# A change to a kernel

A Trainium2 kernel in raw Bass. Each change is traced through the code before it is run; then its result is given, and at the end why.

## The inputs

The reference program's inputs, by name, type and shape:

~~~text
x: float32 [128, 128, 256]
adj: int32 [128, 128, 128]
L0_gnn_weight: float32 [3, 256, 256]
L0_gnn_w_ih: float32 [768, 256]
L0_gnn_w_hh: float32 [768, 256]
L0_gnn_b_ih: float32 [768]
L0_gnn_b_hh: float32 [768]
L1_gnn_W: float32 [256, 256]
L1_gnn_a: float32 [1, 512]
~~~

## The kernel

This version passes the check below. Parts that the changes do not touch are left out, as marked.

~~~python
from contextlib import ExitStack
import concourse.bass as bass
from concourse import mybir
F32 = mybir.dt.float32
F32R = mybir.dt.float32r
F16 = mybir.dt.float16
I32 = mybir.dt.int32
ALU = mybir.AluOpType
ACT = mybir.ActivationFunctionType
AX_X = mybir.AxisListType.X
AX_XY = mybir.AxisListType.XY
AX_XYZ = mybir.AxisListType.XYZ
P = 128
D = 256
KC = D // P
GROUP = 4
T = GROUP * P
LAYERS = 3
# ... lines 19 to 22 left out
HSCALE = 2048.0
NSCALE = 16.0
VSCALE = 16.0
PSCALE = 16384.0
WTOP = 16384.0
ONE_BIT = 8388609.0
TINY = 1e-20
# ... lines 30 to 107 stand in the diff
    return p * 4 + 2 * a + c + 1
def per_graph(p, a, b):
    return p * 8 + 4 * a + b + 1
def per_gate(p, a, layer, c):
    return p * 12 + 4 * layer + 2 * a + c + 1
def per_later_layer(p, a, layer, c):
    return p * 8 + 4 * (layer - 1) + 2 * a + c + 1
def per_load(p):
    return p * 16 + 16
def wait_reached(engine, semaphore, count):
    if not (isinstance(count, int) and count < 1):
        engine.wait_ge(semaphore, count)
def graph_blocks(nc, x, adj, weight, w_ih, w_hh, b_ih, b_hh, att_w, att_a, out):
    graphs = x.shape[0]
    pairs = graphs // (2 * GROUP)
    assert x.shape[1:] == (P, D) and weight.shape[0] == LAYERS and graphs == pairs * 2 * GROUP
    ctx = ExitStack()
    with ctx:
        def sb(name, shape, dtype):
            return ctx.enter_context(nc.sbuf_tensor(name, shape, dtype))
        def sem(name):
            return ctx.enter_context(nc.semaphore(name))
        ident = sb("ident", [P, P], F32)
        wi_hi = sb("wi_hi", [P, LAYERS, KC, 3 * D], F16)
        wi_lo = sb("wi_lo", [P, LAYERS, KC, 3 * D], F16)
        wh_hi = sb("wh_hi", [P, KC, 3 * D], F16)
        wh_lo = sb("wh_lo", [P, KC, 3 * D], F16)
# ... lines 135 to 146 left out
        quarter, per_d, eps, minus_half = (consts[:, i, :] for i in range(4))
        def both(name, shape, dtype):
            return [sb(f"{name}{a}", shape, dtype) for a in range(2)]
# ... lines 150 to 160 stand in the diff
        def bank(name):
            return ctx.enter_context(nc.psum_tensor(name, [P, 512], F32))
        nb_bank, t_bank = bank("nb_bank"), bank("t_bank")
# ... lines 164 to 167 left out
        x_in_loaded = [sem(f"x_in_loaded{a}") for a in range(2)]
        adj_in_loaded = [sem(f"adj_in_loaded{a}") for a in range(2)]
        relu_gnn_ready, first_h_hi_ready = sem("relu_gnn_ready"), sem("first_h_hi_ready")
        adj_s_ready, first_h_lo_ready = sem("adj_s_ready"), sem("first_h_lo_ready")
# ... lines 172 to 181 stand in the diff
        def dram_group(view, index):
            return view[bass.ds(index, 1)].rearrange("n t b d -> (n t) b d")
        def exists(p):
            return not isinstance(p, int) or 0 <= p < pairs
        def load_gnn(sp, p, a):
            index = sp.snap(p * 2 + a)
            wait_reached(sp, relu_gnn_ready, per_group(p - 1, a))
            sp.dma_start(x_in[a][:], dram_group(x_v, index)).then_inc(x_in_loaded[a], 16)
            wait_reached(sp, adj_s_ready, per_group(p - 1, a))
            sp.dma_start(adj_in[a][:], dram_group(adj_v, index)).then_inc(adj_in_loaded[a], 16)
        def statistics(kind, source):
            for b in range(GROUP):
                last = nc.vector.bn_stats(stats[kind][:, b, :], source[:, b, :])
            last.then_inc(stats_ready[kind], 1)
        def stats_gnn(dve, p, a):
            dve.wait_ge(x_in_loaded[a], per_load(p))
            wait_reached(dve, ln_step["gnn"], (per_group(p, a) - 1) * LN_STEPS)
            statistics("gnn", x_in[a])
            dve.wait_ge(adj_in_loaded[a], per_load(p))
            wait_reached(dve, nb_done, per_gate(p - 1, a, 2, 1))
            nc.vector.tensor_scalar(adj_s[a][:], adj_in[a][:], 0.0, NSCALE / HSCALE, ALU.not_equal,
                                    ALU.mult).then_inc(adj_s_ready, 1)
# ... lines 204 to 211 stand in the diff
            for b in range(GROUP):
# ... lines 213 to 227 stand in the diff
            base = (per_group(p, a) - 1) * LN_STEPS
            st = stats[kind]
            total, gap, m2, gap2, gap2_4, m2_d, var, rstd, scaled, shift, var_eps = ln[kind]
            step = ln_step[kind]
            pool.wait_ge(stats_ready[kind], per_group(p, a))
            wait_reached(pool, last_read, per_group(p, a) - 1)
            nc.gpsimd.tensor_tensor(total, st[:, :, 1], st[:, :, 4], ALU.add).then_inc(step, 1)
# ... lines 235 to 247 left out
            pool.wait_ge(step, base + 8)
            nc.gpsimd.tensor_tensor(rstd, var_eps, minus_half, ALU.pow).then_inc(step, 1)
            pool.wait_ge(step, base + 9)
            nc.gpsimd.tensor_tensor(shift, scaled, rstd, ALU.mult).then_inc(step, 1)
        def products(bank_ap, terms, start=True, stop=True):
            todo = [m for w_hi, w_lo, d_hi, d_lo in terms for m in ((w_hi, d_hi), (w_hi, d_lo), (w_lo, d_hi))]
            for i, (w, d) in enumerate(todo):
# ... lines 255 to 296 stand in the diff
                                    ALU.subtract).then_inc(nb_lo_ready, 1)
        with ExitStack() as setup:
            def tmp(name, shape, dtype=F32):
                return setup.enter_context(nc.sbuf_tensor(name, shape, dtype))
            raw_ih = tmp("raw_ih", [P, GATES, D])
            raw_hh = tmp("raw_hh", [P, GATES, D])
            raw_w = tmp("raw_w", [P, LAYERS, KC, D])
# ... lines 304 to 326 left out
            COLS = (slice(0, 2 * D), slice(2 * D, 3 * D))
# ... lines 328 to 337 left out
            def setup_order(fill, side):
                for n, (what, where, which) in enumerate(fills):
                    fill(n, what, where, which)
                    if n == transposed - 1 and "peaks" in side:
                        side["peaks"]()
                    for stage, *group in SETUP_SIDE.get(n, ()):
                        if stage in side:
                            side[stage](0, *group)
# ... lines 346 to 359 left out
            with nc.Block() as block:
                @block.sync
                def _(sp):
                    ih_v = w_ih.rearrange("(c p) e -> p c e", p=P)
                    for half in range(2):
                        sp.dma_start(raw_ih[:, 3 * half:3 * half + 3], ih_v[:, 3 * half:3 * half + 3]).then_inc(
                            loaded["ih_tail" if half else "ih"], 16)
                    sp.dma_start(raw_w[:], weight.rearrange("l (c p) e -> p l c e", p=P)).then_inc(loaded["w"], 16)
                    sp.dma_start(raw_hh[:], w_hh.rearrange("(c p) e -> p c e", p=P)).then_inc(loaded["hh"], 16)
# ... lines 369 to 374 stand in the diff
                        sp.dma_start(bih[:], b_ih.rearrange("(c p) -> p c", p=P)).then_inc(loaded["bih"], 16)
                        sp.dma_start(bhh[:], b_hh.rearrange("(c p) -> p c", p=P)).then_inc(loaded["bhh"], 16)
                @block.gpsimd
                def _(pool):
                    nc.gpsimd.memset(ident[:], 0.0).then_inc(ident_ready, 1)
                    nc.gpsimd.memset(quarter, 0.25)
                    nc.gpsimd.memset(per_d, 1.0 / D)
# ... lines 382 to 389 left out
                def _(pe):
                    def fill(n, what, where, which):
# ... lines 392 to 415 left out
                        elif what == "att":
                            for j in range(KC):
                                last = nc.tensor.transpose(bank[:, j * P:(j + 1) * P],
                                                           raw_att[:, j, where * P:(where + 1) * P], ident[:])
                        elif what == "col":
                            for i in range(2):
                                for j in range(KC):
                                    last = nc.tensor.matmul(bank[:, i * D:(i + 1) * D],
                                                            att_col[:, i, j:j + 1].broadcast_to([P, P]),
                                                            raw_att[:, j, :], start=(j == 0), stop=(j == KC - 1))
                        else:
                            layer, k = where
                            cols = COLS[which]
                            pe.wait_ge(bank_read, transposed)
                            last = products(bank[:, 0:cols.stop - cols.start],
                                            [(w_hi[:, layer, e, k * P:(k + 1) * P], w_lo[:, layer, e, k * P:(k + 1) * P],
# ... lines 432 to 439 stand in the diff
                        if which[0] == "peak":
                            return
                        if n == transposed + 1:
                            act.wait_ge(scale_step, SCALED)
                        hi, _, scale = split_target(*which)
                        act.wait_ge(bank_full, n + 1)
# ... lines 446 to 452 stand in the diff
                    def peak(i, raw, axis, *whats):
                        for what in whats:
                            dve.wait_ge(loaded[what], 16)
# ... lines 456 to 485 left out
                    def fill(n, *which):
# ... lines 487 to 490 left out
                        hi, lo, scale = split_target(*which)
# ... lines 492 to 495 left out
                        hi = hi.bitcast(F32) if hi.dtype == F32R else hi
                        nc.vector.scalar_tensor_tensor(lo, banks[n % len(banks)][:, 0:lo.shape[-1]], scale, hi,
                                                       ALU.mult, ALU.subtract).then_inc(bank_read, 1)
                    def reduce_peaks():
                        peak(0, raw_ih, AX_XY, "ih", "ih_tail")
                        peak(1, raw_w, AX_XYZ, "w")
                        peak(2, raw_hh, AX_XY, "hh")
                        peak(3, raw_att, AX_XY, "att").then_inc(peaks_ready, 1)
# ... lines 504 to 510 stand in the diff
                    nc.vector.tensor_tensor(b_rz[:], bih[:, 0:4], bhh[:, 0:4], ALU.add).then_inc(bias_step, 1)
                    dve.wait_ge(bias_step, 1)
# ... lines 513 to 518 stand in the diff
        s12 = both("s12", [P, GROUP, 2], F32)
        row_scale = both("row_scale", [P, GROUP], F32)
        relu_att = sb("relu_att", [P, GROUP, D], F32)
        dot_terms = sb("dot_terms", [P, GROUP, 2, D], F32)
        vt_hi = sb("vt_hi", [P, KC, T], F16)
        vt_lo = sb("vt_lo", [P, KC, T], F16)
        hn_b = [sb(f"hn_b{c}", [P, T], F32) for c in range(2)]
# ... lines 526 to 528 left out
        n_out = [sb(f"n_out{c}", [P, T], F32) for c in range(2)]
        diff = [sb(f"diff{c}", [P, T], F32) for c in range(2)]
# ... lines 531 to 541 left out
        def after_gates(p):
            return isinstance(p, int) and p == pairs - 1
        def scores_bank(p, a):
            return hn_bank if after_gates(p) and a == 1 else s_bank
        def gather_bank(p, half):
            return r_bank if after_gates(p) and half == 1 else s_bank
        def attend_bank(p, half):
            return (z_bank, nb_bank)[half] if after_gates(p) else w_bank
# ... lines 550 to 563 stand in the diff
        rn_ready, n_pre_ready, diff_ready, zdiff_ready, h_ready = (sem("rn_ready"), sem("n_pre_ready"),
                                                                   sem("diff_ready"), sem("zdiff_ready"),
                                                                   sem("h_ready"))
        ht_lo_ready = sem("ht_lo_ready")
        u_lo_ready, vt_lo_ready, pt_lo_ready = sem("u_lo_ready"), sem("vt_lo_ready"), sem("pt_lo_ready")
        dots_ready = sem("dots_ready")
# ... lines 570 to 572 left out
        inv_ready, row_scale_ready, out_ready = sem("inv_ready"), sem("row_scale_ready"), sem("out_ready")
# ... lines 574 to 581 left out
        def all_pairs(engine, gate, side):
            for stage, *which in HEAD:
                if stage in side:
                    side[stage](0, *which)
            slots(0, gate, side)
            with engine.Fori(1, pairs - 1) as p:
                slots(p, gate, side)
            slots(pairs - 1, gate, side)
            for stage, *which in TAIL:
                if stage in side:
                    side[stage](pairs - 1, *which)
        with nc.Block() as block:
            @block.sync
            def _(sp):
# ... lines 596 to 622 stand in the diff
            def _(pe):
                def gate(p, a, layer, name, c):
# ... lines 625 to 637 stand in the diff
                        products(hn_bank[:], from_h).then_inc(hn_done, 1)
                    elif name == "r":
                        wait_reached(pe, tanh_r_ready, n - 1)
                        products(r_bank[:], from_h, stop=False)
                        if c == 0:
                            pe.wait_ge(nb_lo_ready, per_gate(p, a, layer, 1))
                        products(r_bank[:], from_nb, start=False).then_inc(r_done, 1)
                    elif name == "in":
                        wait_reached(pe, n_pre_ready, n - 1)
                        products(in_bank[:], from_nb).then_inc(in_done, 1)
                    else:
                        wait_reached(pe, tanh_z_ready, n - 1)
# ... lines 650 to 670 stand in the diff
                        pe.wait_ge(hn_ready, per_gate(p, 1, LAYERS - 1, 1))
                    else:
                        wait_reached(pe, vt_lo_ready, per_chunk(p, a, 0) - 1)
                    for b in range(GROUP):
                        last = nc.tensor.transpose(scores_bank(p, a)[:, b * P:(b + 1) * P],
                                                   s12[a][:, b, 1:2].broadcast_to([P, P]), ident[:])
                    last.then_inc(s2_done, 1)
                def probs_transpose(p, a):
                    pe.wait_ge(prob_ready, per_group(p, a))
                    for b in range(GROUP):
                        last = nc.tensor.transpose(s_bank[:, b * P:(b + 1) * P], prob[:, b, :], ident[:])
                    last.then_inc(probs_t_done, 1)
                def gather(p, a, half):
# ... lines 684 to 692 left out
                    for k in range(KC):
                        for i in range(2):
                            b = 2 * half + i
                            target = gather_bank(p, half)[:, (2 * k + i) * P:(2 * k + i + 1) * P]
                            cols = slice(k * P, (k + 1) * P)
                            last = products(target, [(u_hi[a][:, b, cols], u_lo[a][:, b, cols],
                                                      pt_hi[:, b, :], pt_lo[:, b, :])])
                    last.then_inc(gather_done, 1)
                def attend(p, a, half):
                    n = per_chunk(p, a, half)
                    pe.wait_ge(vt_lo_ready, n)
                    if after_gates(p) and a == 0:
                        pe.wait_ge(tanh_z_ready, per_gate(p, 1, LAYERS - 1, 1))
                        pe.wait_ge(nb_lo_ready, per_gate(p, 1, LAYERS - 1, 1))
                    else:
                        wait_reached(pe, out_ready, n - 2 if after_gates(p) else n - 1)
                    for i in range(2):
                        nodes = slice((2 * half + i) * P, (2 * half + i + 1) * P)
                        last = products(attend_bank(p, half)[:, i * D:(i + 1) * D],
                                        [(vt_hi[:, k, nodes], vt_lo[:, k, nodes], wa_hi[:, k, :], wa_lo[:, k, :])
# ... lines 713 to 719 stand in the diff
            def _(act):
                def gate(p, a, layer, name, c):
                    n = per_gate(p, a, layer, c)
                    if name == "hn":
                        act.wait_ge(hn_done, n)
# ... lines 725 to 727 left out
                    elif name == "r":
                        act.wait_ge(r_done, n)
                        wait_reached(act, rn_ready, n - 2)
                        nc.scalar.activation(tanh_r[c][:], r_bank[:], ACT.Tanh, bias=b_rz[:, c:c + 1],
                                             scale=down_half).then_inc(tanh_r_ready, 1)
                    elif name == "z":
                        act.wait_ge(n_pre_ready, n)
                        wait_reached(act, h_ready, n - 2)
                        nc.scalar.activation(n_out[c][:], n_pre[c][:], ACT.Tanh,
                                             bias=bih[:, 4 + c:5 + c]).then_inc(n_ready, 1)
                        act.wait_ge(z_done, n)
                        wait_reached(act, zdiff_ready, n - 2)
                        nc.scalar.activation(tanh_z[c][:], z_bank[:], ACT.Tanh, bias=b_rz[:, 2 + c:3 + c],
# ... lines 741 to 747 stand in the diff
                    wait_reached(act, dots_ready, per_group(p, a) - 1)
                    act.wait_ge(ln_step["att"], per_group(p, a) * LN_STEPS)
                    norm("att", x_res[a], relu_att, relu_att_ready)
                def split_att(p, a):
# ... lines 752 to 761 stand in the diff
                    for b in range(GROUP):
                        last = nc.scalar.activation(prob[:, b, :], score[:, b, :], ACT.Exp,
                                                    bias=minus_max[:, b:b + 1], accum_out=row_sum[:, b:b + 1])
                    last.then_inc(prob_ready, 1)
                def probs_transpose(p, a):
                    act.wait_ge(probs_t_done, per_group(p, a))
                    wait_reached(act, gather_done, per_chunk(p, a, 0) - 1)
                    nc.scalar.activation(pt_hi[:].rearrange("p b t -> p (b t)"), s_bank[:], ACT.Copy,
                                         scale=PSCALE).then_inc(pt_hi_ready, 1)
                def gather(p, a, half):
                    act.wait_ge(gather_done, per_chunk(p, a, half))
                    wait_reached(act, attend_done, per_chunk(p, a, 0) - 1)
                    nc.scalar.activation(vt_hi[:, :, 2 * P * half:2 * P * (half + 1)],
                                         gather_bank(p, half)[:].rearrange("p (k t) -> p k t", k=KC), ACT.Copy,
# ... lines 776 to 782 stand in the diff
            @block.vector
            def _(dve):
                def gate(p, a, layer, name, c):
                    n = per_gate(p, a, layer, c)
                    if name == "r":
# ... lines 788 to 790 left out
                        nc.vector.scalar_tensor_tensor(n_pre[c][:], tanh_r[c][:], 1.0, hn_b[c][:], ALU.add,
                                                       ALU.mult).then_inc(rn_ready, 1)
                    elif name == "in":
                        dve.wait_ge(rn_ready, n)
                        dve.wait_ge(in_done, n)
                        nc.vector.scalar_tensor_tensor(n_pre[c][:], in_bank[:], down_gate, n_pre[c][:], ALU.mult,
                                                       ALU.add).then_inc(n_pre_ready, 1)
                def update(p, a, layer, c):
# ... lines 799 to 805 stand in the diff
                                                   ALU.mult).then_inc(zdiff_ready, 1)
                    dve.wait_ge(zdiff_ready, n)
                    nc.vector.scalar_tensor_tensor(ht[a][:, c, :], diff[c][:], 0.5, n_out[c][:], ALU.mult,
                                                   ALU.add).then_inc(h_ready, 1)
# ... lines 810 to 825 stand in the diff
                    part = x_res[a][:, :, c * P:(c + 1) * P]
                    nc.vector.tensor_tensor(part, part, t_bank[:].rearrange("p (b t) -> p b t", b=GROUP),
                                            ALU.add).then_inc(x1_ready, 1)
                def split_att(p, a):
                    dve.wait_ge(u_hi_ready, per_group(p, a))
                    wait_reached(dve, gather_done, per_chunk(p, 0, 0) - 1)
                    nc.vector.scalar_tensor_tensor(u_lo[a][:], relu_att[:], HSCALE, u_hi[a][:], ALU.mult,
                                                   ALU.subtract).then_inc(u_lo_ready, 1)
                def dots(p, a, half):
                    for b in (2 * half, 2 * half + 1):
                        for i in range(2):
                            last = nc.vector.tensor_tensor_reduce(dot_terms[:, b, i, :], relu_att[:, b, :],
# ... lines 838 to 841 left out
                def scores(p, a):
# ... lines 843 to 874 left out
                def gather(p, a, half):
                    dve.wait_ge(vt_hi_ready, per_chunk(p, a, half))
                    part = slice(2 * P * half, 2 * P * (half + 1))
                    nc.vector.scalar_tensor_tensor(vt_lo[:, :, part],
                                                   gather_bank(p, half)[:].rearrange("p (k t) -> p k t", k=KC),
                                                   VSCALE / (HSCALE * PSCALE), vt_hi[:, :, part],
                                                   ALU.mult, ALU.subtract).then_inc(vt_lo_ready, 1)
# ... lines 882 to 904 stand in the diff
        "L1_gnn_a"]
def kernel(**inputs):
# ... lines 907 to 920 left out
~~~

## The check

Each version is built for the chip and then run in the instruction-level simulator with its race detector on. The run must end, and the outputs must be finite and agree with the reference within bounds. A version can fail by a data race, a semaphore race, a deadlock, NaN or inf, wrong values, a read of memory that it has not written, or a refusal by the build. The simulator fills memory that was never written with NaN and refuses most reads of bytes that still belong to an earlier tile. The race detector takes semaphore waits and drains, with what follows from them, as order. Queue order serves between TensorE's matmuls and transposes, except in the row-tile case below; on another engine it does not order a compute instruction's write after an earlier compute instruction's read, whatever the distance. It also counts as data races, when nothing orders them, two engines on one PSUM bank and 32-partition quadrant, reads included; two matmuls from different row tiles of one tiling mode into one bank and quadrant; and two Pool instructions in which different Q7 cores both read or both write the same 16 partitions, the cores being counted from each operand's start partition. A wait on an engine's compute instruction covers its earlier compute instructions. Most reads of SBUF or PSUM bytes last written under another tensor's name are refused, padding included.

## Change 1, to the kernel above

~~~diff
--- before.py
+++ after.py
@@ -30,78 +30,72 @@
 STEPS = ("hn0", "r0", "in0", "z0", "hn1", "r1", "in1", "z1")
 SIDE = {
     (0, 0): [("residual", 1, 0, -1), ("update", 1, 2, 1, -1)],
-    (0, 1): [("first_transpose", 1, 0, 0)],
+    (0, 1): [("load_gnn", 0, 1)],
     (0, 2): [("neighbours", 1, 0, 0, 0)],
     (0, 3): [("residual", 1, 1, -1), ("split_att", 0, -1)],
-    (0, 4): [("first_transpose", 1, 1, 0), ("update", 0, 0, 0, 0)],
+    (0, 4): [("update", 0, 0, 0, 0), ("split_state", 0, 1, 0, 0), ("transpose", 0, 1, 0, 0)],
     (0, 5): [("neighbours", 1, 0, 1, 0), ("dots", 0, 0, -1)],
     (0, 6): [("stats_att", 1, -1)],
     (0, 7): [("dots", 0, 1, -1)],
-    (1, 0): [("update", 0, 0, 1, 0)],
-    (1, 1): [("transpose", 0, 1, 0, 0)],
-    (1, 2): [("split_state", 0, 1, 0, 0), ("apply_att", 1, -1)],
-    (1, 3): [("transpose", 0, 1, 1, 0)],
-    (1, 4): [("update", 1, 0, 0, 0), ("neighbours", 0, 1, 0, 0)],
-    (1, 5): [("split_state", 0, 1, 1, 0)],
-    (1, 6): [("neighbours", 0, 1, 1, 0)],
+    (1, 0): [("update", 0, 0, 1, 0), ("split_state", 0, 1, 1, 0), ("transpose", 0, 1, 1, 0)],
+    (1, 2): [("neighbours", 0, 1, 0, 0), ("apply_att", 1, -1), ("load_gnn", 1, 1)],
+    (1, 4): [("update", 1, 0, 0, 0), ("split_state", 1, 1, 0, 0), ("transpose", 1, 1, 0, 0)],
+    (1, 5): [("neighbours", 0, 1, 1, 0)],
     (1, 7): [("split_att", 1, -1)],
-    (2, 0): [("update", 1, 0, 1, 0)],
-    (2, 1): [("transpose", 1, 1, 0, 0), ("scores", 0, -1)],
-    (2, 2): [("split_state", 1, 1, 0, 0)],
+    (2, 0): [("update", 1, 0, 1, 0), ("split_state", 1, 1, 1, 0), ("transpose", 1, 1, 1, 0)],
+    (2, 1): [("scores", 0, -1)],
+    (2, 2): [("neighbours", 1, 1, 0, 0)],
     (2, 3): [("softmax", 0, -1)],
-    (2, 4): [("update", 0, 1, 0, 0), ("split_state", 1, 1, 1, 0), ("neighbours", 1, 1, 0, 0)],
-    (2, 5): [("transpose", 1, 1, 1, 0)],
+    (2, 4): [("update", 0, 1, 0, 0), ("split_state", 0, 2, 0, 0), ("transpose", 0, 2, 0, 0)],
+    (2, 5): [("neighbours", 1, 1, 1, 0)],
     (2, 6): [("probs_transpose", 0, -1)],
-    (2, 7): [("neighbours", 1, 1, 1, 0)],
-    (3, 0): [("update", 0, 1, 1, 0)],
-    (3, 1): [("transpose", 0, 2, 0, 0), ("gather", 0, 0, -1)],
-    (3, 2): [("split_state", 0, 2, 0, 0), ("dots", 1, 0, -1)],
-    (3, 3): [("transpose", 0, 2, 1, 0), ("gather", 0, 1, -1)],
-    (3, 4): [("update", 1, 1, 0, 0), ("neighbours", 0, 2, 0, 0), ("dots", 1, 1, -1)],
-    (3, 5): [("split_state", 0, 2, 1, 0), ("attend", 0, 0, -1)],
-    (3, 6): [("neighbours", 0, 2, 1, 0)],
+    (3, 0): [("update", 0, 1, 1, 0), ("split_state", 0, 2, 1, 0), ("transpose", 0, 2, 1, 0)],
+    (3, 1): [("gather", 0, 0, -1)],
+    (3, 2): [("neighbours", 0, 2, 0, 0), ("dots", 1, 0, -1)],
+    (3, 3): [("gather", 0, 1, -1)],
+    (3, 4): [("update", 1, 1, 0, 0), ("split_state", 1, 2, 0, 0), ("transpose", 1, 2, 0, 0), ("dots", 1, 1, -1)],
+    (3, 5): [("attend", 0, 0, -1), ("neighbours", 0, 2, 1, 0)],
     (3, 7): [("attend", 0, 1, -1)],
-    (4, 0): [("update", 1, 1, 1, 0), ("scores", 1, -1)],
-    (4, 1): [("transpose", 1, 2, 0, 0)],
-    (4, 2): [("split_state", 1, 2, 0, 0), ("softmax", 1, -1)],
-    (4, 3): [("transpose", 1, 2, 1, 0), ("stats_gnn", 0, 1)],
-    (4, 4): [("update", 0, 2, 0, 0), ("neighbours", 1, 2, 0, 0)],
-    (4, 5): [("probs_transpose", 1, -1), ("split_state", 1, 2, 1, 0), ("apply_gnn", 0, 1)],
-    (4, 6): [("neighbours", 1, 2, 1, 0), ("split_gnn", 0, 1)],
+    (4, 0): [("update", 1, 1, 1, 0), ("split_state", 1, 2, 1, 0), ("transpose", 1, 2, 1, 0), ("scores", 1, -1),
+             ("load_att", 0, 0), ("store", 0, -1)],
+    (4, 2): [("neighbours", 1, 2, 0, 0), ("softmax", 1, -1)],
+    (4, 3): [("stats_gnn", 0, 1)],
+    (4, 4): [("update", 0, 2, 0, 0)],
+    (4, 5): [("probs_transpose", 1, -1), ("apply_gnn", 0, 1), ("neighbours", 1, 2, 1, 0)],
+    (4, 6): [("split_gnn", 0, 1), ("first_transpose", 0, 0, 1), ("first_transpose", 0, 1, 1)],
     (4, 7): [("gather", 1, 0, -1)],
     (5, 0): [("residual", 0, 0, 0), ("update", 0, 2, 1, 0)],
-    (5, 1): [("first_transpose", 0, 0, 1), ("gather", 1, 1, -1)],
+    (5, 1): [("gather", 1, 1, -1)],
     (5, 2): [("attend", 1, 0, -1), ("neighbours", 0, 0, 0, 1), ("stats_gnn", 1, 1)],
-    (5, 3): [("residual", 0, 1, 0), ("attend", 1, 1, -1)],
-    (5, 4): [("first_transpose", 0, 1, 1), ("update", 1, 2, 0, 0)],
+    (5, 3): [("residual", 0, 1, 0), ("attend", 1, 1, -1), ("load_att", 1, 0), ("store", 1, -1)],
+    (5, 4): [("update", 1, 2, 0, 0)],
     (5, 5): [("neighbours", 0, 0, 1, 1), ("stats_att", 0, 0)],
     (5, 6): [("apply_gnn", 1, 1)],
-    (5, 7): [("split_gnn", 1, 1), ("apply_att", 0, 0)],
+    (5, 7): [("split_gnn", 1, 1), ("first_transpose", 1, 0, 1), ("first_transpose", 1, 1, 1), ("apply_att", 0, 0)],
 }
 SETUP_SIDE = {
     9: [("stats_gnn", 0)],
     14: [("apply_gnn", 0)],
-    18: [("split_gnn", 0)],
+    18: [("split_gnn", 0), ("first_transpose", 0, 0), ("first_transpose", 0, 1)],
     20: [("stats_gnn", 1)],
-    23: [("first_transpose", 0, 0)],
     24: [("neighbours", 0, 0)],
-    26: [("first_transpose", 0, 1)],
     28: [("neighbours", 0, 1)],
 }
-HEAD = [("apply_gnn", 1), ("split_gnn", 1)]
+HEAD = [("load_att", 0), ("load_att", 1), ("apply_gnn", 1), ("split_gnn", 1), ("first_transpose", 1, 0),
+        ("first_transpose", 1, 1)]
 LAST_SLOT_SIDE = {
     (5, 0): [("residual", 0, 0, 0), ("update", 0, 2, 1, 0)],
     (5, 1): [("gather", 1, 1, -1), ("attend", 1, 0, -1)],
     (5, 2): [("residual", 0, 1, 0), ("stats_att", 0, 0)],
-    (5, 3): [("attend", 1, 1, -1)],
+    (5, 3): [("attend", 1, 1, -1), ("load_att", 1, 0), ("store", 1, -1)],
     (5, 4): [("update", 1, 2, 0, 0), ("apply_att", 0, 0)],
     (5, 5): [("split_att", 0, 0)],
 }
 TAIL = [("update", 1, 2, 1), ("residual", 1, 0), ("residual", 1, 1), ("stats_att", 1), ("dots", 0, 0),
         ("dots", 0, 1), ("scores", 0), ("apply_att", 1), ("split_att", 1), ("softmax", 0), ("dots", 1, 0),
         ("dots", 1, 1), ("probs_transpose", 0), ("scores", 1), ("gather", 0, 0), ("gather", 0, 1),
-        ("softmax", 1), ("attend", 0, 0), ("probs_transpose", 1), ("attend", 0, 1), ("gather", 1, 0),
-        ("gather", 1, 1), ("attend", 1, 0), ("attend", 1, 1)]
+        ("softmax", 1), ("attend", 0, 0), ("probs_transpose", 1), ("attend", 0, 1), ("store", 0), ("gather", 1, 0),
+        ("gather", 1, 1), ("attend", 1, 0), ("attend", 1, 1), ("store", 1)]
 def per_group(p, a):
     return p * 2 + a + 1
 def per_chunk(p, a, c):
@@ -150,11 +144,9 @@
         x_in = both("x_in", [P, GROUP, D], F32)
         adj_in = both("adj_in", [P, GROUP, P], I32)
         adj_s = both("adj_s", [P, GROUP, P], F16)
-        h_hi = both("h_hi", [P, KC, GROUP, P], F16)
-        h_lo = both("h_lo", [P, KC, GROUP, P], F16)
+        h_s = both("h_s", [P, KC, 2, GROUP, P], F16)
         ht = both("ht", [P, KC, T], F32)
-        ht_hi = [both(f"ht_hi{q}_", [P, KC, T], F16) for q in range(2)]
-        ht_lo = [both(f"ht_lo{q}_", [P, KC, T], F16) for q in range(2)]
+        ht_s = [both(f"ht_s{q}_", [P, KC, 2, T], F16) for q in range(2)]
         nb_hi = both("nb_hi", [P, KC, T], F16)
         nb_lo = both("nb_lo", [P, KC, T], F16)
         relu_gnn = sb("relu_gnn", [P, GROUP, D], F32)
@@ -172,10 +164,9 @@
         stats_ready = {k: sem(f"stats_{k}_ready") for k in KINDS}
         ln_step = {k: sem(f"ln_step_{k}") for k in KINDS}
         LN_STEPS = 10
-        first_ht_hi_ready, nb_hi_ready = sem("first_ht_hi_ready"), sem("nb_hi_ready")
-        first_ht_lo_ready, nb_lo_ready = sem("first_ht_lo_ready"), sem("nb_lo_ready")
-        h_lo_ready, x1_ready = sem("h_lo_ready"), sem("x1_ready")
-        nb_done, first_t_done = sem("nb_done"), sem("first_t_done")
+        nb_hi_ready, nb_lo_ready, nb_done, x1_ready = sem("nb_hi_ready"), sem("nb_lo_ready"), sem("nb_done"), sem("x1_ready")
+        first_ht_landed = [[sem(f"first_ht_landed{a}{c}") for c in range(KC)] for a in range(2)]
+        h_landed = [[[sem(f"h_landed{layer}{a}{c}") for c in range(KC)] for a in range(2)] for layer in range(1, LAYERS)]
         x_v = x.rearrange("(n b) t d -> n t b d", b=GROUP)
         out_v = out.rearrange("(n b) t d -> n t b d", b=GROUP)
         adj_v = adj.rearrange("(n b) s t -> n s b t", b=GROUP)
@@ -204,8 +195,8 @@
         def split_gnn(dve, p, a):
             dve.wait_ge(first_h_hi_ready, per_group(p, a))
             for c in range(KC):
-                last = nc.vector.scalar_tensor_tensor(h_lo[a][:, c], relu_gnn[:, :, c * P:(c + 1) * P], HSCALE,
-                                                      h_hi[a][:, c], ALU.mult, ALU.subtract)
+                last = nc.vector.scalar_tensor_tensor(h_s[a][:, c, 1], relu_gnn[:, :, c * P:(c + 1) * P], HSCALE,
+                                                      h_s[a][:, c, 0], ALU.mult, ALU.subtract)
             last.then_inc(first_h_lo_ready, 1)
         def norm(kind, source, target, ready):
             rstd, shift = ln[kind][7], ln[kind][9]
@@ -213,15 +204,15 @@
                 last = nc.scalar.activation(target[:, b, :], source[:, b, :], ACT.Relu,
                                             bias=shift[:, b:b + 1], scale=rstd[:, b:b + 1])
             last.then_inc(ready, 1)
+        z_done, ht_ready, sp_step = sem("z_done"), sem("ht_ready"), sem("sp_step")
         def apply_gnn(act, p, a):
-            wait_reached(act, first_t_done, per_chunk(p, a, 0) - 1)
             wait_reached(act, first_h_lo_ready, per_group(p, a) - 1)
             act.wait_ge(ln_step["gnn"], per_group(p, a) * LN_STEPS)
             norm("gnn", x_in[a], relu_gnn, relu_gnn_ready)
             wait_reached(act, nb_done, per_gate(p - 1, a, 2, 1))
             act.wait_ge(relu_gnn_ready, per_group(p, a))
             for c in range(KC):
-                last = nc.scalar.activation(h_hi[a][:, c], relu_gnn[:, :, c * P:(c + 1) * P], ACT.Copy,
+                last = nc.scalar.activation(h_s[a][:, c, 0], relu_gnn[:, :, c * P:(c + 1) * P], ACT.Copy,
                                             scale=HSCALE)
             last.then_inc(first_h_hi_ready, 1)
         def norm_factors(pool, kind, p, a, last_read):
@@ -255,42 +246,30 @@
                 last = nc.tensor.matmul(bank_ap, w, d, start=start and i == 0,
                                         stop=stop and i == len(todo) - 1)
             return last
-        def group_transposes(source, blocks):
-            for b in range(GROUP):
-                last = nc.tensor.transpose(t_bank[:, b * P:(b + 1) * P], blocks(source, b), ident[:])
-            return last
-        def first_transpose_pe(pe, p, a, c):
-            pe.wait_ge(relu_gnn_ready, per_group(p, a))
-            wait_reached(pe, first_ht_lo_ready, per_chunk(p, a, c) - 1)
-            wait_reached(pe, x1_ready, per_chunk(p - 1, a, c))
-            group_transposes(relu_gnn, lambda s, b: s[:, b, c * P:(c + 1) * P]).then_inc(first_t_done, 1)
         def neighbours_pe(pe, p, a, layer, c):
             n = per_gate(p, a, layer, c)
             if layer == 0:
                 pe.wait_ge(first_h_lo_ready, per_group(p, a))
                 pe.wait_ge(adj_s_ready, per_group(p, a))
             else:
-                pe.wait_ge(h_lo_ready, per_later_layer(p, a, layer, c))
+                pe.wait_ge(h_landed[layer - 1][a][c], per_load(p))
             wait_reached(pe, nb_lo_ready, n - 1)
             for b in range(GROUP):
                 block_ap = nb_bank[:, b * P:(b + 1) * P]
-                nc.tensor.matmul(block_ap, h_hi[a][:, c, b, :], adj_s[a][:, b, :], start=True, stop=False)
-                last = nc.tensor.matmul(block_ap, h_lo[a][:, c, b, :], adj_s[a][:, b, :],
+                nc.tensor.matmul(block_ap, h_s[a][:, c, 0, b, :], adj_s[a][:, b, :], start=True, stop=False)
+                last = nc.tensor.matmul(block_ap, h_s[a][:, c, 1, b, :], adj_s[a][:, b, :],
                                         start=False, stop=True)
             last.then_inc(nb_done, 1)
-        def first_transpose_act(act, p, a, c):
-            act.wait_ge(first_t_done, per_chunk(p, a, c))
-            nc.scalar.activation(ht[a][:, c, :], t_bank[:], ACT.Copy)
-            nc.scalar.activation(ht_hi[0][a][:, c, :], t_bank[:], ACT.Copy,
-                                 scale=HSCALE).then_inc(first_ht_hi_ready, 1)
+        def first_transpose_sp(sp, p, a, c):
+            sp.wait_ge(first_h_lo_ready, per_group(p, a))
+            sp.sem_inc(sp_step, 1)
+            wait_reached(sp, z_done, per_gate(p - 1, a, LAYERS - 1, KC - 1))
+            sp.sem_inc(sp_step, 1)
+            sp.dma_start_transpose(ht_s[0][a][:, c].rearrange("p s (b t) -> p (s b) t", b=GROUP),
+                                   h_s[a][:, c].rearrange("p s b t -> p (s b t)")).then_inc(first_ht_landed[a][c], 16)
         def neighbours_act(act, p, a, layer, c):
             act.wait_ge(nb_done, per_gate(p, a, layer, c))
             nc.scalar.activation(nb_hi[a][:, c, :], nb_bank[:], ACT.Copy).then_inc(nb_hi_ready, 1)
-        def low_part(lo, whole, hi, ready):
-            nc.vector.scalar_tensor_tensor(lo, whole, HSCALE, hi, ALU.mult, ALU.subtract).then_inc(ready, 1)
-        def first_transpose_dve(dve, p, a, c):
-            dve.wait_ge(first_ht_hi_ready, per_chunk(p, a, c))
-            low_part(ht_lo[0][a][:, c, :], t_bank[:], ht_hi[0][a][:, c, :], first_ht_lo_ready)
         def neighbours_dve(dve, p, a, layer, c):
             dve.wait_ge(nb_hi_ready, per_gate(p, a, layer, c))
             nc.vector.tensor_tensor(nb_lo[a][:, c, :], nb_bank[:], nb_hi[a][:, c, :],
@@ -369,6 +348,8 @@
                     sp.dma_start(raw_att[:], att_w.rearrange("(c p) f -> p c f", p=P)).then_inc(loaded["att"], 16)
                     load_gnn(sp, 0, 0)
                     load_gnn(sp, 0, 1)
+                    setup_order(lambda *fill: None, {
+                        "first_transpose": lambda *which: first_transpose_sp(sp, *which)})
                     with nc.allow_non_contiguous_dma(reason="small vectors, once"):
                         sp.dma_start(att_col[:], att_a.rearrange("o (w k p) -> p (o w) k", w=2, p=P)).then_inc(
                             loaded["col"], 16)
@@ -432,8 +413,7 @@
                                               ih_hi[:, e, cols], ih_lo[:, e, cols]) for e in range(KC)])
                         last.then_inc(bank_full, 1)
                     pe.wait_ge(ident_ready, 3)
-                    setup_order(fill, {"first_transpose": lambda *which: first_transpose_pe(pe, *which),
-                                       "neighbours": lambda p, a, c: neighbours_pe(pe, p, a, 0, c)})
+                    setup_order(fill, {"neighbours": lambda p, a, c: neighbours_pe(pe, p, a, 0, c)})
                 @block.scalar
                 def _(act):
                     def fill(n, *which):
@@ -446,7 +426,6 @@
                         nc.scalar.activation(hi, banks[n % len(banks)][:, 0:hi.shape[-1]], ACT.Copy,
                                              scale=scale).then_inc(hi_ready, 1)
                     setup_order(fill, {"apply_gnn": lambda p, a: apply_gnn(act, p, a),
-                                       "first_transpose": lambda *which: first_transpose_act(act, *which),
                                        "neighbours": lambda p, a, c: neighbours_act(act, p, a, 0, c)})
                 @block.vector
                 def _(dve):
@@ -504,7 +483,6 @@
                     setup_order(fill, {"peaks": reduce_peaks,
                                        "stats_gnn": lambda p, a: stats_gnn(dve, p, a),
                                        "split_gnn": lambda p, a: split_gnn(dve, p, a),
-                                       "first_transpose": lambda *which: first_transpose_dve(dve, *which),
                                        "neighbours": lambda p, a, c: neighbours_dve(dve, p, a, 0, c)})
                     for what in ("bih", "bhh"):
                         dve.wait_ge(loaded[what], 16)
@@ -513,6 +491,7 @@
                     nc.vector.tensor_scalar(b_rz[:], b_rz[:], 0.5, None, ALU.mult)
                     nc.vector.tensor_scalar(b_hn[:], bhh[:, 4:6], 0.5, None, ALU.mult)
         x_res = both("x_res", [P, GROUP, D], F32)
+        x_out = both("x_out", [P, GROUP, D], F32)
         adj_att = both("adj_att", [P, GROUP, P], I32)
         u_hi = both("u_hi", [P, GROUP, D], F16)
         u_lo = both("u_lo", [P, GROUP, D], F16)
@@ -550,14 +529,13 @@
         x_res_loaded = [sem(f"x_res_loaded{a}") for a in range(2)]
         adj_att_loaded = [sem(f"adj_att_loaded{a}") for a in range(2)]
         out_stored = [sem(f"out_stored{a}") for a in range(2)]
-        hn_done, r_done, in_done, z_done = sem("hn_done"), sem("r_done"), sem("in_done"), sem("z_done")
-        t_done, res_t_done = sem("t_done"), sem("res_t_done")
+        hn_done, r_done, in_done = sem("hn_done"), sem("r_done"), sem("in_done")
+        res_t_done = sem("res_t_done")
         gather_done, s2_done, probs_t_done, attend_done = (sem("gather_done"), sem("s2_done"), sem("probs_t_done"),
                                                        sem("attend_done"))
         hn_ready, tanh_r_ready, n_ready, tanh_z_ready = (sem("hn_ready"), sem("tanh_r_ready"), sem("n_ready"),
                                                          sem("tanh_z_ready"))
         ht_hi_ready = sem("ht_hi_ready")
-        h_hi_ready = sem("h_hi_ready")
         relu_att_ready = sem("relu_att_ready")
         u_hi_ready, vt_hi_ready, prob_ready, pt_hi_ready = (sem("u_hi_ready"), sem("vt_hi_ready"),
                                                              sem("prob_ready"), sem("pt_hi_ready"))
@@ -596,27 +574,22 @@
                 def store(p, a):
                     index = sp.snap(p * 2 + a)
                     sp.wait_ge(out_ready, per_chunk(p, a, 1))
-                    sp.dma_start(dram_group(out_v, index), x_res[a][:]).then_inc(out_stored[a], 16)
+                    sp.dma_start(dram_group(out_v, index), x_out[a][:]).then_inc(out_stored[a], 16)
                 def load_att(p, a):
                     index = sp.snap(p * 2 + a)
-                    wait_reached(sp, out_stored[a], per_load(p - 1))
+                    wait_reached(sp, out_ready, per_chunk(p - 1, a, 1))
                     sp.dma_start(x_res[a][:], dram_group(x_v, index)).then_inc(x_res_loaded[a], 16)
                     wait_reached(sp, mask_ready, per_group(p - 1, a))
                     sp.dma_start(adj_att[a][:], dram_group(adj_v, index)).then_inc(adj_att_loaded[a], 16)
-                def pair(p):
-                    for a in range(2):
-                        if exists(p + 1):
-                            load_gnn(sp, p + 1, a)
-                    for a in range(2):
-                        if exists(p - 1):
-                            store(p - 1, a)
-                        load_att(p, a)
-                pair(0)
-                with sp.Fori(1, pairs - 1) as p:
-                    pair(p)
-                pair(pairs - 1)
-                for a in range(2):
-                    store(pairs - 1, a)
+                def transpose(p, a, layer, c):
+                    sp.wait_ge(ht_lo_ready, per_later_layer(p, a, layer, c))
+                    sp.sem_inc(sp_step, 1)
+                    sp.dma_start_transpose(h_s[a][:, c].rearrange("p s b t -> p (s b) t"),
+                                           ht_s[layer % 2][a][:, c].rearrange("p s t -> p (s t)")).then_inc(
+                                               h_landed[layer - 1][a][c], 16)
+                all_pairs(sp, lambda *step: None, {
+                    "load_gnn": lambda p, a: load_gnn(sp, p, a), "store": store, "load_att": load_att,
+                    "transpose": transpose, "first_transpose": lambda *which: first_transpose_sp(sp, *which)})
                 for a in range(2):
                     sp.wait_ge(out_stored[a], per_load(pairs - 1))
             @block.tensor
@@ -625,13 +598,14 @@
                     n = per_gate(p, a, layer, c)
                     row = {"hn": 4, "r": 0, "in": 4, "z": 2}[name] + c
                     cols = slice(row * P, (row + 1) * P)
-                    from_h = [(wh_hi[:, k, cols], wh_lo[:, k, cols], ht_hi[layer % 2][a][:, k, :],
-                               ht_lo[layer % 2][a][:, k, :]) for k in range(KC)]
+                    from_h = [(wh_hi[:, k, cols], wh_lo[:, k, cols], ht_s[layer % 2][a][:, k, 0, :],
+                               ht_s[layer % 2][a][:, k, 1, :]) for k in range(KC)]
                     from_nb = [(wi_hi[:, layer, k, cols], wi_lo[:, layer, k, cols], nb_hi[a][:, k, :],
                                 nb_lo[a][:, k, :]) for k in range(KC)]
                     if name == "hn":
                         if c == 0 and layer == 0:
-                            pe.wait_ge(first_ht_lo_ready, per_chunk(p, a, 1))
+                            for k in range(KC):
+                                pe.wait_ge(first_ht_landed[a][k], per_load(p))
                         elif c == 0:
                             pe.wait_ge(ht_lo_ready, per_later_layer(p, a, layer, 1))
                         wait_reached(pe, hn_ready, n - 1)
@@ -650,21 +624,12 @@
                         products(z_bank[:], from_h + from_nb).then_inc(z_done, 1)
                 def columns_of(source, b):
                     return source[:, b * P:(b + 1) * P]
-                def transpose(p, a, layer, c):
-                    pe.wait_ge(h_ready, per_gate(p, a, layer - 1, c))
-                    wait_reached(pe, h_lo_ready, per_later_layer(p, a, layer, c) - 1)
-                    if layer == 1 and a == 0 and c == 0:
-                        pe.wait_ge(first_ht_lo_ready, per_chunk(p, 1, 1))
-                    group_transposes(ht[a][:, c, :], columns_of).then_inc(t_done, 1)
                 def residual(p, a, c):
                     pe.wait_ge(h_ready, per_gate(p, a, LAYERS - 1, c))
                     wait_reached(pe, x1_ready, per_chunk(p, a, c) - 1)
-                    if a == 0 and c == 0:
-                        pe.wait_ge(h_lo_ready, per_later_layer(p, 1, 2, 1))
-                    if exists(p + 1) and (a, c) != (0, 0):
-                        before = (0, 0) if a == 0 else ((0, 1) if c == 0 else (1, 0))
-                        pe.wait_ge(first_ht_lo_ready, per_chunk(p + 1, *before))
-                    group_transposes(ht[a][:, c, :], columns_of).then_inc(res_t_done, 1)
+                    for b in range(GROUP):
+                        last = nc.tensor.transpose(t_bank[:, b * P:(b + 1) * P], ht[a][:, c, b * P:(b + 1) * P], ident[:])
+                    last.then_inc(res_t_done, 1)
                 def scores(p, a):
                     pe.wait_ge(dots_ready, per_group(p, a))
                     if after_gates(p) and a == 1:
@@ -713,7 +678,6 @@
                                          for k in range(KC)])
                     last.then_inc(attend_done, 1)
                 all_pairs(pe, gate, {
-                    "first_transpose": lambda *which: first_transpose_pe(pe, *which), "transpose": transpose,
                     "residual": residual, "neighbours": lambda *which: neighbours_pe(pe, *which), "gather": gather,
                     "scores": scores, "probs_transpose": probs_transpose, "attend": attend})
             @block.scalar
@@ -741,7 +705,7 @@
                                              scale=down_half).then_inc(tanh_z_ready, 1)
                 def split_state(p, a, layer, c):
                     act.wait_ge(h_ready, per_gate(p, a, layer - 1, c))
-                    nc.scalar.activation(ht_hi[layer % 2][a][:, c, :], ht[a][:, c, :],
+                    nc.scalar.activation(ht_s[layer % 2][a][:, c, 0, :], ht[a][:, c, :],
                                          ACT.Copy, scale=HSCALE).then_inc(ht_hi_ready, 1)
                 def apply_att(p, a):
                     wait_reached(act, u_lo_ready, per_group(p, a) - 1)
@@ -752,10 +716,6 @@
                     wait_reached(act, gather_done, per_chunk(p, 0, 0) - 1)
                     act.wait_ge(relu_att_ready, per_group(p, a))
                     nc.scalar.activation(u_hi[a][:], relu_att[:], ACT.Copy, scale=HSCALE).then_inc(u_hi_ready, 1)
-                def transpose(p, a, layer, c):
-                    act.wait_ge(t_done, per_later_layer(p, a, layer, c))
-                    nc.scalar.activation(h_hi[a][:, c].rearrange("p b t -> p (b t)"), t_bank[:], ACT.Copy,
-                                         scale=HSCALE).then_inc(h_hi_ready, 1)
                 def softmax(p, a):
                     act.wait_ge(minus_max_ready, per_group(p, a))
                     wait_reached(act, probs_t_done, per_group(p, a) - 1)
@@ -776,7 +736,6 @@
                                          scale=VSCALE / (HSCALE * PSCALE)).then_inc(vt_hi_ready, 1)
                 all_pairs(act, gate, {
                     "apply_gnn": lambda p, a: apply_gnn(act, p, a), "apply_att": apply_att, "split_state": split_state,
-                    "first_transpose": lambda *which: first_transpose_act(act, *which), "transpose": transpose,
                     "neighbours": lambda *which: neighbours_act(act, *which), "split_att": split_att,
                     "gather": gather, "softmax": softmax,
                     "probs_transpose": probs_transpose})
@@ -799,7 +758,10 @@
                     n = per_gate(p, a, layer, c)
                     dve.wait_ge(n_ready, n)
                     wait_reached(dve, h_ready, n - 2)
-                    nc.vector.tensor_tensor(diff[c][:], ht[a][:, c, :], n_out[c][:], ALU.subtract).then_inc(diff_ready, 1)
+                    if layer == 0:
+                        dve.wait_ge(ht_ready, per_chunk(p, a, c))
+                    nc.vector.scalar_tensor_tensor(diff[c][:], ht[a][:, c, :], 1.0 / HSCALE if layer == 0 else 1.0,
+                                                   n_out[c][:], ALU.mult, ALU.subtract).then_inc(diff_ready, 1)
                     dve.wait_ge(diff_ready, n)
                     dve.wait_ge(tanh_z_ready, n)
                     nc.vector.scalar_tensor_tensor(diff[c][:], tanh_z[c][:], 1.0, diff[c][:], ALU.add,
@@ -810,16 +772,12 @@
                 def split_state(p, a, layer, c):
                     q = layer % 2
                     dve.wait_ge(ht_hi_ready, per_later_layer(p, a, layer, c))
-                    low_part(ht_lo[q][a][:, c, :], ht[a][:, c, :], ht_hi[q][a][:, c, :], ht_lo_ready)
+                    nc.vector.scalar_tensor_tensor(ht_s[q][a][:, c, 1, :], ht[a][:, c, :], HSCALE, ht_s[q][a][:, c, 0, :],
+                                                   ALU.mult, ALU.subtract).then_inc(ht_lo_ready, 1)
                 def stats_att(p, a):
                     dve.wait_ge(x1_ready, per_chunk(p, a, 1))
                     wait_reached(dve, ln_step["att"], (per_group(p, a) - 1) * LN_STEPS)
                     statistics("att", x_res[a])
-                def transpose(p, a, layer, c):
-                    dve.wait_ge(h_hi_ready, per_later_layer(p, a, layer, c))
-                    nc.vector.scalar_tensor_tensor(h_lo[a][:, c].rearrange("p b t -> p (b t)"), t_bank[:], HSCALE,
-                                                   h_hi[a][:, c].rearrange("p b t -> p (b t)"), ALU.mult,
-                                                   ALU.subtract).then_inc(h_lo_ready, 1)
                 def residual(p, a, c):
                     dve.wait_ge(x_res_loaded[a], per_load(p))
                     dve.wait_ge(res_t_done, per_chunk(p, a, c))
@@ -882,23 +840,31 @@
                 def attend(p, a, half):
                     dve.wait_ge(attend_done, per_chunk(p, a, half))
                     dve.wait_ge(row_scale_ready, per_group(p, a))
+                    wait_reached(dve, out_stored[a], per_load(p - 1))
                     for i in range(2):
                         b = 2 * half + i
                         last = nc.vector.scalar_tensor_tensor(
-                            x_res[a][:, b, :], attend_bank(p, half)[:, i * D:(i + 1) * D],
+                            x_out[a][:, b, :], attend_bank(p, half)[:, i * D:(i + 1) * D],
                             row_scale[a][:, b:b + 1], x_res[a][:, b, :], ALU.mult, ALU.add)
                     last.then_inc(out_ready, 1)
                 all_pairs(dve, gate, {
                     "stats_gnn": lambda p, a: stats_gnn(dve, p, a), "split_gnn": lambda p, a: split_gnn(dve, p, a),
                     "stats_att": stats_att,
                     "update": update, "split_state": split_state,
-                    "first_transpose": lambda *which: first_transpose_dve(dve, *which),
-                    "transpose": transpose, "residual": residual, "split_att": split_att, "dots": dots,
+                    "residual": residual, "split_att": split_att, "dots": dots,
                     "neighbours": lambda *which: neighbours_dve(dve, *which), "gather": gather, "scores": scores,
                     "probs_transpose": probs_transpose, "attend": attend})
             @block.gpsimd
             def _(pool):
+                def whole_state(p, a, c):
+                    pool.wait_ge(first_ht_landed[a][c], per_load(p))
+                    wait_reached(pool, res_t_done, per_chunk(p - 1, a, c))
+                    nc.gpsimd.tensor_tensor(ht[a][:, c, :], ht_s[0][a][:, c, 0, :], ht_s[0][a][:, c, 1, :],
+                                            ALU.add).then_inc(ht_ready, 1)
+                whole_state(0, 0, 0)
+                whole_state(0, 0, 1)
                 all_pairs(pool, lambda *step: None, {
+                    "first_transpose": whole_state,
                     "stats_gnn": lambda p, a: norm_factors(pool, "gnn", p, a, relu_gnn_ready),
                     "stats_att": lambda p, a: norm_factors(pool, "att", p, a, relu_att_ready)})
 _INS = ["x", "adj", "L0_gnn_weight", "L0_gnn_w_ih", "L0_gnn_w_hh", "L0_gnn_b_ih", "L0_gnn_b_hh", "L1_gnn_W",
~~~

### Trace

1. The hunks, in the diff's order.
- Tables: `SIDE` drops group-1 `first_transpose` at slot 0, regroups update, split_state and transpose, and adds `load_gnn`, `load_att` and `store`. `SETUP_SIDE`, `HEAD`, `LAST_SLOT_SIDE` and `TAIL` change likewise.
- `h_hi/h_lo` become `h_s` [P, KC, 2, GROUP, P]; `ht_hi/ht_lo` become `ht_s` [P, KC, 2, T].
- New semaphores: `first_ht_landed`, `h_landed`, `ht_ready`, `sp_step`. `t_done`, `first_t_done`, `h_hi_ready`, `h_lo_ready` and two more go.
- `split_gnn` and `apply_gnn` write `h_s`; `apply_gnn` loses its `first_t_done` wait.
- TensorE, ScalarE and VectorE transpose stages give way to `dma_start_transpose` on SP, in setup and main.
- `x_out` is added; `store` reads it; `attend` writes it after `out_stored`.
- `load_att` waits for `out_ready` instead of `out_stored`; SP now follows `all_pairs`.
- TensorE gates read `ht_s`; `residual` loses its `h_lo_ready` and `first_ht_lo_ready` waits.
- `update` scales `ht` by 1/HSCALE at layer 0; Pool's `whole_state` fills `ht`.

2. Is the DMA transpose legal? Its source is [128, 1024] F16 in SBUF and its destination is [128, 8, 128] F16 in SBUF. The Trainium skill's DMA page wants a 2-byte dtype, an SBUF destination, partitions in multiples of 16 and an HWDGE queue. All hold. It also warns of two transposing streams corrupting each other; every transpose here is issued from SP, so there is one stream. For `h_s`, destination blocks s*4+b match the source order s, b, t. This closes.

3. Can the first transpose overwrite `ht_s[0][a]` while layer 2 still reads it? It waits for `z_done` at `per_gate(p - 1, a, 2, 1)`. At p = 1, a = 0 that is 0+8+0+1+1 = 10, the final z gate of that group's layer 2. At p = 0 the counts are -2 and 0, so the wait is skipped, with no earlier use to protect. The layer-2 transpose out of `ht_s[0]` landed before `neighbours` layer 2, which feeds those gates. The Pool read precedes `ht_ready`, which update 0 waits for. Closed by `z_done`.

4. Is `h_s` overwritten early? `transpose` at layer 1 waits for `ht_lo_ready`. That follows update 0, whose gates needed both `nb_lo` halves and both `first_ht_landed`, so both the TensorE reads and the DMA reads of the old `h_s` are finished. `apply_gnn` writes plane 0 only after `nb_done` at `per_gate(p - 1, a, 2, 1)`. Its rewrite of `relu_gnn` follows `first_h_lo_ready`, which covers the VectorE read and, through `first_h_hi_ready`, the ScalarE one. No gap here.

5. `whole_state` on Pool adds two SBUF F16 inputs into F32 SBUF, which is legal. The sum is HSCALE times h, and `update` at layer 0 multiplies by 1/2048, so the scale agrees. Its write of `ht` waits for `res_t_done(p-1, a, c)`. `ht_ready` counts go a0c0, a0c1, a1c0, a1c1, matching `per_chunk`.

6. Could Pool stall in a circle? At (4,6) it waits for residual (0,1) of p, which TensorE issues at (5,3). At (5,7) it waits for residual (1,1), issued at the next (0,3). Those depend on layer-2 updates, not on later Pool work; `stats_att` for group 1 comes at (0,6), afterwards. SP at (4,6) waits for slot 4's z1, which does not need the later `load_att(1)`. No cycle appears.

7. How often is each `x_res` loaded? In the main block `all_pairs` first runs `for stage, *which in HEAD: side[stage](0, *which)`. The new `HEAD` begins `("load_att", 0), ("load_att", 1)`, so SP issues `load_att(0, 0)` and `load_att(0, 1)`. Then `slots(0, ...)` runs. The table holds `("load_att", 0, 0)` at (4, 0), whose last number is the pair offset, as in `("store", 0, -1)` or `("residual", 0, 0, 0)`. Offset 0 at p = 0 is pair 0 again: `load_att(0, 0)`. Entry (5, 3) likewise gives `load_att(0, 1)` a second time.

8. Might `slots` drop it? Its body is left out and unchanged, but offset-0 entries such as `update` and `residual` must run for pair 0, and the earlier tables contained no `load_att`. On the printed lines nothing distinguishes it.

9. Are the two loads ordered? At p = 0 `wait_reached(sp, out_ready, per_chunk(-1, 0, 1))` has count -4+0+1+1 = -2, so no wait is issued. `mask_ready` has count `per_group(-1, 0)` = -1, also skipped. Between the two loads SP waits only on first-transpose, load_gnn and `ht_lo_ready` conditions; none of those follows from `x_res_loaded[0]`. Both DMAs write all of `x_res[0]` and `adj_att[0]`. The Trainium skill's DMA page states that two DMAs on one queue are not ordered in their writes without a completion wait. No wait for `x_res_loaded[0]` orders this write after write.

10. Consequences downstream. VectorE's `residual(0, 0, 0)` waits `x_res_loaded[0]` for `per_load(0)` = 16, which the first load alone meets, while the second load may still write the tile that the residual reads and updates. The semaphore ends pair 0 at 32, so pair 1's wait for 32 is already met before pair 1's load arrives, and residual can touch `x_res` in flight. The same increments both go to the semaphore of the 16 wait, and the second DMA's write comes before that wait in the schedule.

11. Remaining places. `x_out` is written after `out_stored` at `per_load(p-1)`, and `store` follows `out_ready`; `load_att` for later pairs follows the last `attend` read. `t_bank` is now used only by residuals, guarded by `x1_ready`. `load_gnn` keeps its waits. `x_out` adds 8 KiB per partition; the full total cannot be formed from the printed lines.

12. Weighing: the transposes and the Pool addition appear sound. The fault expected first is the double `load_att` of pair 0, certain on every schedule: two DMA writes to one tile. A semaphore race is the nearest alternative label, since both increments go to one semaphore. The forecast is a data race.

Verdict before the run: it fails with a data race (chance of passing: 14 in 100).

### Result

The version failed with a data race.

~~~text
RaceCondition: Single-core race (core 0)
READ(x_res0) without proper synchronization with prior op WRITE(x_res0) that updates x_res_loaded0 to 32, but this READ only waited on x_res_loaded0 >= 16. The prior op is SDMA packets on HWDGE queue of SP (qSPDynamicHW) engines 0,1,2,3,4,5,6,7,8,9,10,11,12,13,14,15 (#32 on engine 0).
Prior Instruction I-574 :  SP DMACopy out=[dt.float32@x_res0_set:[[1024, 128], [256, 4], [1, 256]]] in=[dt.float32@in_x_dram_set:[[256, 128], [32768, 4], [1, 256]]] queue=qSPDynamicHW mode=Copy oob_is_err=True cce_op=AluOpType.bypass single_packet=False ant_dge_precooked=True  update:S[x_res_loaded0]+=16
Current Instruction I-4219 : DVE TensorTensor wait:S[res_t_done]>=1 out=[dt.float32@x_res0_set:[[1024, 128], [256, 4], [1, 128]]] in=[dt.float32@x_res0_set:[[1024, 128], [256, 4], [1, 128]], dt.float32@t_bank_set:[[512, 128], [1, 512]]] op=AluOpType.add  update:S[x1_ready]++1
~~~

## Trying a fix

Steps 7 to 10 found this: I-574 raises x_res_loaded0 to 32 while I-4219, the first residual, waits only for 16. The (4, 0) and (5, 3) entries already load every pair, the first included, so the two load_att entries of HEAD must go.

~~~diff
--- before.py
+++ after.py
@@ -82,5 +82,5 @@
     28: [("neighbours", 0, 1)],
 }
-HEAD = [("load_att", 0), ("load_att", 1), ("apply_gnn", 1), ("split_gnn", 1), ("first_transpose", 1, 0),
+HEAD = [("apply_gnn", 1), ("split_gnn", 1), ("first_transpose", 1, 0),
         ("first_transpose", 1, 1)]
 LAST_SLOT_SIDE = {
~~~

Each x_res and adj_att tile is then loaded once per pair, after out_ready and mask_ready of the pair before, and the counts 16, 32 and so on match per_load. Each load stands before its residual and after the previous attend, in the last slot too, so no circle appears. The risk left is a fault in later pairs that the first one hid, in the transposes, Pool's whole_state or the left-out slots. Chance of passing: 82 in 100.

The patched version passed the check.

The pass confirms that the doubled loads were the fault and that no other one shows in this check; the patched version was not run on a chip. It cures the fault and adds no wait. What it gives up is the early issue of pair 0's `load_att` in `HEAD`: those loads now start at (4, 0) and (5, 3). The group-1 duplicate went with the same line, and no run tested it alone.

## Why change 1 failed

A wait on a DMA's semaphore does not by itself cover a later write whose increment its count leaves out, as the message itself applies it; an extra load leaves every later count one load short.

Before the change, SP's `pair(p)` called `load_att(p, a)` once for each pair and group, so `per_load(p)` was exact.

A chip would be exposed too: the DMA page of the Trainium skill says that only the full completion count shows that data has landed, and a late second load could overwrite the residual sum. Such a corruption was not run.

The trace in hindsight. The forecast was right. Step 7 decided it by finding the second `load_att` for pair 0, and step 10 named the relation that was reported.

Step 12 puts another pair first: "two DMA writes to one tile". The reported pair is a DMA write and a VectorE read.

Step 8 rested on the left-out body of `slots`. The value 32 in the message confirms that the second load runs. The pass of the patched version also supports steps 2 to 6, as far as a simulator pass can.

To carry over. When DMA loads move from a hand-written loop into a schedule table with a prologue, count the loads of each tile for the first pair across prologue and slots, and compare the increments with the count each consumer waits for.
